# A change to a kernel

A Trainium2 kernel in raw Bass. Each change is traced through the code before it is run; then its result is given, and at the end why.

## The inputs

From the reference program:

~~~python
kernel_name = 'mk_seq_preln_d1_jaxref_r8_3629d3'
~~~

The reference program's inputs, by name, type and shape:

~~~text
L0_attn_x: float32 [8, 512, 128]
L0_attn_norm_w: float32 [128]
L0_attn_W_in: float32 [512, 128]
L0_attn_conv_w: float32 [256, 1, 4]
L0_attn_conv_b: float32 [256]
L0_attn_W_dt: float32 [256, 256]
L0_attn_b_dt: float32 [256]
L0_attn_W_B: float32 [16, 256]
L0_attn_W_C: float32 [16, 256]
L0_attn_A_log: float32 [256, 16]
L0_attn_D_param: float32 [256]
L0_attn_W_out: float32 [128, 256]
L0_attn_residual_scale: float32 []
L0_ffn_Wg: float32 [128, 16]
L0_ffn_w1: float32 [16, 128, 512]
L0_ffn_w2: float32 [16, 512, 128]
~~~

## The kernel

This version passes the check below. Parts that the changes do not touch are left out, as marked.

~~~python
from contextlib import ExitStack
import concourse.bass as bass
from concourse import mybir
ALU = mybir.AluOpType
ACT = mybir.ActivationFunctionType
AX_X = mybir.AxisListType.X
F32 = mybir.dt.float32
BF16 = mybir.dt.bfloat16
I32 = mybir.dt.int32
P = 128
SEG = 10
SLOT = SEG + 1
SPW = 6
WIN = SPW * SEG
COLS = WIN + 1
TAPS = 4
GRID = WIN + TAPS
# ... lines 18 to 23 stand in the diff
    eng.wait_ge(sem, n)
def mamba_moe(nc, x, norm_w, W_in, conv_w, conv_b, W_dt, b_dt, W_B, W_C, A_log, D_param, W_out,
              residual_scale, Wg, w1, w2, out):
    B, T, DM = x.shape
    DI, NST = A_log.shape
    E, _, F = w1.shape
    H = DI // P
    RH = NST * B
    ROWS = H * RH
    NSEG = (T + SEG - 1) // SEG
    NWIN = (NSEG + SPW - 1) // SPW
    TILES = B * GRID // P
# ... lines 36 to 43 left out
    with ExitStack() as ctx:
        def sb(name, shape, dt=F32):
            return ctx.enter_context(nc.sbuf_tensor(name, shape, dt))
        def sem(name):
            return ctx.enter_context(nc.semaphore(name))
# ... lines 49 to 53 left out
        xx_d = dram("xx_d", (NWIN, P, TILES * DM))
        x1_d = dram("x1_d", (TOK, DM))
        h2_d = dram("h2_d", (TOK, DM))
        lg_d = dram("lg_d", (TOK, E))
# ... lines 58 to 64 stand in the diff
        conv_c = sb("conv_c", [P, H, TAPS])
        cbh = sb("cbh", [P, H])
        bdt = sb("bdt", [P, H])
        dpar = sb("dpar", [P, H])
        asc = sb("asc", [P, H, NST])
# ... lines 70 to 79 stand in the diff
        tri = sb("tri", [P, P])
        iota_i = sb("iota_i", [P, E], I32)
# ... lines 82 to 84 left out
        z = sb("z", [P, H * NST * B * WIN])
        dA = sb("dA", [P, RING, ROWS * SLOT])
# ... lines 87 to 96 stand in the diff
        xnT = sb("xnT", [P, B, GRID])
        bst = sb("bst", [P, TILES, 6])
# ... lines 99 to 105 left out
        thx = sb("thx", [P, H, B * COLS])
        xc = sb("xc", [P, H, B * COLS])
        sgn = sb("sgn", [P, H, B * COLS])
        sgc = sb("sgc", [P, H, B * COLS])
        dtb = sb("dtb", [P, H, B * COLS])
        u = sb("u", [P, H, B * COLS])
        dxc = sb("dxc", [P, H, B * COLS])
        bcraw = sb("bcraw", [P, B * COLS])
# ... lines 114 to 116 left out
        cs = sb("cs", [P, B * COLS], BF16)
        yg = sb("yg", [P, H, B, GRID])
        h2b = sb("h2b", [P, TILES, DM])
        h2T = sb("h2T", [P, TILES, P])
# ... lines 121 to 128 stand in the diff
            return t[:, r, :].rearrange("p (r c) -> p r c", c=SLOT)
        def bank(k):
            return ps[:, k, :]
        def bankc(k):
            return ps[:, k, 0:B * COLS]
# ... lines 134 to 137 left out
        ld_w = sem("ld_w"); ld_bc = sem("ld_bc"); ld_x = sem("ld_x"); ld_xx = sem("ld_xx")
        ld_bb = [sem(f"ld_bb{r}") for r in range(RING)]; ld_b0 = sem("ld_b0")
        st_pad = sem("st_pad"); st_b = sem("st_b"); st_b0 = sem("st_b0"); st_xx = sem("st_xx")
        st_x1 = sem("st_x1"); st_lg = sem("st_lg"); st_zero = sem("st_zero")
        const_pool = sem("const_pool"); const_dve = sem("const_dve"); asc_s = sem("asc_s")
        taps_ready = sem("taps_ready"); wtr_done = sem("wtr_done"); w_ready = sem("w_ready")
        rs_s = sem("rs_s"); fin_s = sem("fin_s"); iom_s = sem("iom_s")
        ln_stat = sem("ln_stat"); ln_small = sem("ln_small"); xn_ready = sem("xn_ready")
# ... lines 146 to 159 stand in the diff
        op_done = sem("op_done"); x1_done = sem("x1_done"); st2_done = sem("st2_done")
        rstd2_done = sem("rstd2_done"); h2_ready = sem("h2_ready"); h2T_done = sem("h2T_done")
        h2T_ready = sem("h2T_ready"); lg_done = sem("lg_done"); lg_ready = sem("lg_ready")
        stat_step = sem("stat_step"); stat2_step = sem("stat2_step")
        N_WLOAD = 11
        LAST_SEGS = NSEG - SPW * (NWIN - 1)
# ... lines 166 to 186 left out
        ld_lg = sem("ld_lg"); ld_h2 = sem("ld_h2"); ld_x1 = sem("ld_x1")
        ld_we = [sem(f"ld_we{k}") for k in range(WR)]
        ld_xe = [sem(f"ld_xe{k}") for k in range(WR)]
        rt = sem("rt"); ex_done = sem("ex_done"); pre_mm = sem("pre_mm")
        idx_ready = sem("idx_ready"); scattered = sem("scattered")
        xeT_done = sem("xeT_done"); xeT_ready = sem("xeT_ready"); up_done = sem("up_done")
        relu_a = sem("relu_a"); relu_b = sem("relu_b"); down_done = sem("down_done")
        eo_ready = sem("eo_ready"); st_eo = [sem(f"st_eo{q}") for q in range(2)]
        gathered = [sem(f"gathered{k}") for k in range(4)]
        fin_done = sem("fin_done"); st_out = sem("st_out")
# ... lines 197 to 392 left out
        def _(sp):
# ... lines 394 to 419 left out
            sp.dma_start(disp_d.rearrange("(p k) m -> p k m", p=P),
                         zeros[:].unsqueeze(1).to_broadcast([P, NT, P])).then_inc(st_zero, 16)
            def store_xx(v):
                sp.wait_ge(xn_ready, v + 1)
                sp.dma_start(xx_d[bass.ds(v, 1)].rearrange("o p c -> p (o c)"),
                             xx[:].rearrange("p i m -> p (i m)")).then_inc(st_xx, 16)
            def store_b(v):
                sp.wait_ge(bsb_ready, v + 1)
                sp.dma_start(b_d[bass.ds(v, 1)].rearrange("o s n c -> (o n) s c"),
                             bsb[32:32 + NST].rearrange("p s b t -> p s (b t)")).then_inc(st_b, 16)
                sp.wait_ge(st_b, 16 * (v + 1))
            def spread_b(w, s, first=False):
                S = SPW * w + s
                at_least(sp, bm_done, 2 * (S - RING + 1))
                sp.dma_start(bb[:, s % RING, :],
                             b_d[bass.ds(w, 1), s].rearrange("o n c -> o (n c)")
                             .to_broadcast([P, NST * BS])).then_inc(ld_bb[s % RING], 16)
            def load_x(v):
                sp.wait_ge(xT_done, v)
                for q in range(2):
                    src = xpad[bass.ds(WIN * v - 3 + q * T, (TILES - 1) * 2 * T + GRID), :]
                    src = bass.AP(tensor=src.tensor, offset=src.offset,
                                  ap=[[DM, GRID], [2 * T * DM, TILES], [1, DM]])
                    sp.dma_start(xt[q * GRID:(q + 1) * GRID, :, :], src).then_inc(ld_x, 16)
# ... lines 444 to 449 left out
            def store_out(o, n):
                sp.wait_ge(h2_ready, o + 1)
                for buf, dst in ((xxr, x1_d), (h2b, h2_d)):
                    for q in range(2):
# ... lines 454 to 456 left out
                        sp.dma_start(d, buf[q * GRID + 3:q * GRID + 3 + n, :, :]).then_inc(st_x1, 16)
            def store_lg(o, n):
                sp.wait_ge(lg_ready, o + 1)
                for q in range(2):
# ... lines 461 to 463 left out
                    sp.dma_start(d, lgb[q * GRID + 3:q * GRID + 3 + n, :, :]).then_inc(st_lg, 16)
# ... lines 465 to 468 left out
            sp.dma_start(b0_d, b0s[32:32 + NST, :]).then_inc(st_b0, 16)
            sp.wait_ge(st_b0, 16)
            sp.dma_start(b0b[:].rearrange("p n b -> p (n b)"),
                         b0_d.rearrange("(o n) b -> o (n b)", o=1).to_broadcast([P, NST * B])).then_inc(ld_b0, 16)
# ... lines 473 to 478 left out
            def iteration(w, prep, ln, out_, nseg):
                for s in range(nseg):
                    if s == 0 and out_:
                        load_xx(w - 1)
                    if s == 1 and out_ == 2:
# ... lines 484 to 499 stand in the diff
                iteration(w, True, 2, 2, SPW)
            iteration(NWIN - 3, True, 1, 2, SPW)
            iteration(NWIN - 2, True, 0, 2, SPW)
            iteration(NWIN - 1, False, 0, 2, LAST_SEGS)
# ... lines 504 to 507 left out
            sp.wait_ge(st_x1, 64 * NWIN)
            sp.wait_ge(st_lg, 32 * NWIN)
# ... lines 510 to 512 left out
        def _(pool):
            pool.memset(ident[:], 0.0).then_inc(const_pool, 1)
# ... lines 515 to 518 left out
            for k, off in enumerate((0, 64, 96)):
                pool.affine_select(out=sel[:], in_=sel[:], compare_op=ALU.not_equal, fill=1.0, base=-off,
                                   pattern=[[-1, NST], [0, P]], channel_multiplier=1).then_inc(const_pool, 1)
# ... lines 522 to 528 left out
            def ln_pool(v):
                pool.wait_ge(ln_stat, v + 1)
                n = [0]
                def step(ins):
                    n[0] += 1
                    ins.then_inc(ln_small, 1)
                    pool.wait_ge(ln_small, LNK * v + n[0])
                rstd, q, q2, q3, r2, r12, a1 = (lnp[:, k, :] for k in range(7))
                step(pool.tensor_tensor(rstd, ve[:], neghalf_e[:], ALU.pow))
                step(pool.tensor_tensor(q, rstd, rstd, ALU.mult))
                step(pool.tensor_tensor(q2, q, mv[:, :, 1], ALU.mult))
                step(pool.tensor_tensor(q3, q2, eps_rms[:], ALU.add))
                step(pool.tensor_tensor(r2, q3, neghalf_e[:], ALU.pow))
                step(pool.tensor_tensor(r12, rstd, r2, ALU.mult))
                step(pool.tensor_tensor(a1, rstd, ones4[:], ALU.add))
                step(pool.tensor_tensor(q, mv[:, :, 0], rstd, ALU.mult))
            def make_u(v):
                pool.wait_ge(dt_step, 2 * (v + 1))
# ... lines 547 to 552 stand in the diff
                pool.wait_ge(ld_bb[s % RING], 16 * (SPW // RING * w + s // RING + 1))
                at_least(pool, y_done, S - RING + 1)
                us = cols(u, hf)[:, :, SEG * s + 1:SEG * s + 1 + SEG]
                hr = rows(h, s % RING)
                for k in range(4):
                    n0, nn = k * NST // 4, NST // 4
                    o = hr[:, hf * RH + n0 * B:hf * RH + (n0 + nn) * B, 1:SLOT]
                    ins = pool.tensor_tensor(
                        o.rearrange("p (n b) t -> p n b t", b=B),
                        us.unsqueeze(1).to_broadcast([P, nn, B, SEG]),
                        bb[:, s % RING, n0 * BS:(n0 + nn) * BS].rearrange("p (n b t) -> p n b t", b=B, t=SEG),
# ... lines 564 to 570 stand in the diff
            def out_pool(o):
                pool.wait_ge(st2_done, o + 1)
                pool.tensor_tensor(rstd2[:], ve2[:], neghalf_e[:], ALU.pow).then_inc(rstd2_done, 1)
# ... lines 574 to 579 stand in the diff
            for hf in range(H):
                pool.tensor_tensor(sqb[:, hf * RH:(hf + 1) * RH].rearrange("p (n b) -> p n b", b=B),
                                   cols(u, hf)[:, :, 0].unsqueeze(1).to_broadcast([P, NST, B]),
                                   b0b[:], ALU.mult).then_inc(pre_done, 1)
# ... lines 584 to 586 left out
            products(0, 1, 0)
# ... lines 588 to 603 stand in the diff
                        products(w, s + 2, 0)
                    elif prep:
                        products(w + 1, s + 2 - SPW, 0)
            iteration(0, True, 1, 0, SPW)
# ... lines 608 to 614 left out
        def _(act):
            act.wait_ge(ld_w, 16 * N_WLOAD)
            act.activation(asc[:], asc[:], ACT.Tanh, scale=0.1).then_inc(asc_s, 1)
            act.wait_ge(asc_s, 1)
            act.activation(asc[:], asc[:], ACT.Exp, scale=10.0).then_inc(asc_s, 1)
            act.wait_ge(asc_s, 2)
            act.mul(asc[:], asc[:], -1.0 / 16.0).then_inc(asc_s, 1)
            act.activation(rs[:], rs[:], ACT.Tanh, scale=0.5).then_inc(rs_s, 1)
            act.mul(cbh[:], cbh[:], 0.5).then_inc(asc_s, 1)
            act.wait_ge(asc_s, 4)
            def evac_xT(v):
                act.wait_ge(xT_done, v + 1)
                at_least(act, g_done, 2 * v)
                act.copy(xnT[:].rearrange("p b t -> p (b t)"), bank(B_XT)).then_inc(xnT_ready, 1)
            def decay(w, s):
                S = SPW * w + s
                act.wait_ge(tanh_done, w + 1)
                at_least(act, scan_done, S - RING + 1)
                act.activation(rows(dA, s % RING)[:, :, 1:SLOT], zall[:, :, SEG * s:SEG * (s + 1)],
                               ACT.Exp, scale=16.0).then_inc(exp_done, 1)
            def take_over(w):
                act.wait_ge(sg_made, 2 * (w + 1))
                at_least(act, yg_done, SPW * w)
                act.copy(sgc[:], sgn[:]).then_inc(sg_ready, 1)
                act.wait_ge(xc_ready, w + 1)
# ... lines 640 to 724 stand in the diff
            dve.memset(eps_rms[:], 1e-6)
            dve.memset(ones4[:], 1.0)
            dve.memset(guard8[:], 1e-8 / MAX_NORM)
            dve.memset(spb[:], -0.0505 * 0.5 / 0.0495)
            dve.memset(z[:, 14 * P:16 * P], 0.0).then_inc(const_dve, 1)
# ... lines 730 to 732 left out
            ins.then_inc(const_dve, 1)
            def ln_stats(v, src, b6, m2, e1, ready, count, step, done):
# ... lines 735 to 744 left out
                dve.tensor_scalar(e1[:], m2[:, :, 1], 1e-5, None, ALU.add).then_inc(done, 1)
            def ln_in(v):
                ln_stats(v, xt, bst, mv, ve, ld_x, 32 * (v + 1), stat_step, ln_stat)
            def ln_apply(v):
                dve.wait_ge(ln_small, 8 * (v + 1))
                at_least(dve, st_xx, 16 * v)
                for i in range(TILES):
                    dve.tensor_scalar(xx[:, i, :], xt[:, i, :], lnp[:, 6, i:i + 1], lnp[:, 1, i:i + 1],
                                      ALU.mult, ALU.subtract)
                for i in range(TILES):
                    ins = dve.tensor_scalar(xt[:, i, :], xt[:, i, :], mv[:, i, 0:1], lnp[:, 5, i:i + 1],
                                            ALU.subtract, ALU.mult)
                ins.then_inc(xn_ready, 1)
            def make_xc(v):
                for hf in range(H):
                    dve.wait_ge(x_read, 2 * v + hf + 1)
# ... lines 761 to 774 stand in the diff
                n = [0]
                def step(ins):
                    n[0] += 1
                    ins.then_inc(cs_step, 1)
                    dve.wait_ge(cs_step, 5 * v + n[0])
                step(dve.tensor_copy(cs[:], bcraw[:]))
                step(dve.tensor_tensor(bcraw[64:P], bcraw[64:P], cs[64:P], ALU.subtract))
# ... lines 782 to 799 stand in the diff
                dve.wait_ge(y_done, S + 1)
                dve.wait_ge(sg_ready, w + 1)
                if s == 0:
                    at_least(dve, op_done, w)
                dve.tensor_tensor(
                    yg[:].rearrange("p h b t -> p (h b) t")[:, :, 3 + SEG * s:3 + SEG * (s + 1)],
# ... lines 806 to 812 stand in the diff
                dve.wait_ge(h0_ready, S + 1)
                hs = h[:, s % RING, :]
                dve.tensor_tensor_scan(hs, dA[:, s % RING, :], hs, 0.0, ALU.mult, ALU.add).then_inc(scan_done, 1)
                dve.wait_ge(scan_done, S + 1)
                hr = rows(h, s % RING)
                hl = hr[:, :, SEG]
                if not last:
                    dve.tensor_tensor(sqb[:], hl, hl, ALU.mult).then_inc(sq_done, 1)
                if s > 0:
# ... lines 822 to 827 stand in the diff
                    m = h4[:, :, n0 * B:n1 * B, 0:SEG]
                    dve.tensor_tensor(m, m, ps[:, j, 0:(n1 - n0) * BS].rearrange("p (r t) -> p r t", t=SEG)
# ... lines 830 to 836 stand in the diff
            def add_out(o):
                dve.wait_ge(op_done, o + 1)
                dve.wait_ge(ld_xx, 16 * (o + 1))
                dve.scalar_tensor_tensor(out=xxr[:].rearrange("p i m -> p (i m)"), in0=bank(B_OUT), scalar=rs[:, 0:1],
                                         in1=xxr[:].rearrange("p i m -> p (i m)"), op0=ALU.mult,
                                         op1=ALU.add).then_inc(x1_done, 1)
            def out_stats(o):
                ln_stats(o, xxr, bst2, mv2, ve2, x1_done, o + 1, stat2_step, st2_done)
            def make_h2(o):
                dve.wait_ge(rstd2_done, o + 1)
                at_least(dve, st_x1, 64 * o)
                at_least(dve, h2T_done, o)
                for i in range(TILES):
# ... lines 850 to 859 stand in the diff
                dve.tensor_copy(lgb[:].rearrange("p i e -> p (i e)"), ps[:, B_LG, 0:TILES * E]).then_inc(lg_ready, 1)
# ... lines 861 to 867 left out
            dve.tensor_scalar(nat[:, 8:10, :], win_n[:, 2:4, :], 0.5, None, ALU.mult).then_inc(taps_ready, 1)
# ... lines 869 to 873 left out
            dve.tensor_copy(wT[:, 12:16, :].rearrange("p k c -> p (k c)"), ps[:, 3, :])
            dve.tensor_copy(wT[:, 16:18, :].rearrange("p k c -> p (k c)"), ps[:, 4, 0:2 * P]).then_inc(w_ready, 1)
            dve.wait_ge(rs_s, 1)
            dve.tensor_scalar(rs[:], rs[:], 0.25, 0.25, ALU.mult, ALU.add).then_inc(rs_s, 1)
# ... lines 878 to 921 stand in the diff
            with dve.Fori(3, NWIN - 2) as w:
                iteration(w, True, 1, 2, SPW)
# ... lines 924 to 935 stand in the diff
        def _(pe):
# ... lines 937 to 944 left out
            def turn_x(v):
                pe.wait_ge(xn_ready, v + 1)
                at_least(pe, bc_read, v)
                at_least(pe, bsb_ready, v)
                if isinstance(v, int) and v == 1:
                    pe.wait_ge(b0_ready, 1)
# ... lines 951 to 988 stand in the diff
                                        yg[:, hf].rearrange("p b t -> p (b t)")[:, i * P:(i + 1) * P],
                                        wT[:, 16 + hf, :], start=(hf == 0), stop=(hf == H - 1))
# ... lines 991 to 1015 stand in the diff
                pe.wait_ge(cs_step, 5 * (w + 1))
                n0, n1 = NCH[j]
                for n in range(n0, n1):
                    ins = pe.matmul(ps[:, j, (n - n0) * BS:(n - n0 + 1) * BS], sel[:, n, :],
# ... lines 1020 to 1022 left out
            def sum_states(w, s, j):
                S = SPW * w + s
                pe.wait_ge(cm_done, 3 * S + j + 1)
# ... lines 1026 to 1032 left out
            def add_dx(w, s):
                pe.wait_ge(dxc_ready, 2 * (w + 1))
                pe.matmul(ps[:, YB, 0:H * BS], ident[:],
                          dxc[:].rearrange("p h (b c) -> p (h b) c", c=COLS)[:, :, SEG * s:SEG * (s + 1)],
                          start=False, stop=True).then_inc(y_done, 1)
            pe.wait_ge(w_ready, 1)
# ... lines 1039 to 1089 stand in the diff
        'L0_attn_residual_scale', 'L0_ffn_Wg', 'L0_ffn_w1', 'L0_ffn_w2']
def kernel(**inputs):
# ... lines 1092 to 1108 left out
~~~

## The check

Each version is built for the chip and then run in the instruction-level simulator with its race detector on. The run must end, and the outputs must be finite and agree with the reference within bounds. A version can fail by a data race, a semaphore race, a deadlock, NaN or inf, wrong values, a read of memory that it has not written, or a refusal by the build. The simulator fills memory that was never written with NaN and refuses most reads of bytes that still belong to an earlier tile.

## Change 1, to the kernel above

~~~diff
--- before.py
+++ after.py
@@ -18,6 +18,7 @@
 RING = 3
 CAP_MISS = 65536.0
 MAX_NORM = 20.0
+E_MAX = 2.0 ** 57
 def at_least(eng, sem, n):
     if isinstance(n, int) and n <= 0:
         return
@@ -58,7 +59,9 @@
         disp_d = dram("disp_d", (TOK, DM))
         eo_d = dram("eo_d", (TOK, DM))
         ident = sb("ident", [P, P])
-        norm_w8 = sb("norm_w8", [P, P])
+        ones_r = sb("ones_r", [B, P])
+        bound_w = sb("bound_w", [P, 1])
+        e_max = sb("e_max", [P, 1])
         zeros = sb("zeros", [P, P])
         sel = sb("sel", [P, NST, P], BF16)
         wT = sb("wT", [P, 18, P])
@@ -70,10 +73,10 @@
         nw = sb("nw", [P, 1])
         rs = sb("rs", [P, 1])
         wg_s = sb("wg_s", [P, E])
-        half_e = sb("half_e", [P, B])
+        half_e = sb("half_e", [B, 1])
         eps_rms = sb("eps_rms", [P, TILES])
         ones4 = sb("ones4", [P, TILES])
-        guard8 = sb("guard8", [P, B])
+        guard8 = sb("guard8", [B, 1])
         neghalf_e = sb("neghalf_e", [P, TILES])
         spb = sb("spb", [P, 1])
         pad = sb("pad", [P, 1])
@@ -87,10 +90,12 @@
         h = sb("h", [P, RING, ROWS * SLOT])
         bb = sb("bb", [P, RING, NST * BS])
         sqb = sb("sqb", [P, ROWS])
-        s8 = sb("s8", [P, B])
-        nrm8 = sb("nrm8", [P, B])
-        nrt8 = sb("nrt8", [P, B])
-        fac8 = sb("fac8", [P, B])
+        s_p = sb("s_p", [P, B])
+        s8 = sb("s8", [B, 1])
+        nrm8 = sb("nrm8", [B, 1])
+        nrt8 = sb("nrt8", [B, 1])
+        fac8 = sb("fac8", [B, 1])
+        fac_d = sb("fac_d", [B, B])
         xt = sb("xt", [P, TILES, DM])
         xx = sb("xx", [P, TILES, DM])
         xxr = sb("xxr", [P, TILES, DM])
@@ -121,8 +126,8 @@
         lgb = sb("lgb", [P, TILES, E])
         ps = ctx.enter_context(nc.psum_tensor("ps", [P, 8, 512], F32))
         YB, NB, P0, P1, P2 = 3, 4, 5, 6, 7
-        B_XH, B_G, B_DT = (P0, P2), (P0, P2), (P1, P0)
-        B_XT, B_BC, B_H2, B_OUT, B_LG = P2, P2, P0, P1, P1
+        B_XH = B_G = B_DT = (P0, P2)
+        B_XT = B_BC = B_H2 = B_OUT = B_LG = P1
         def cols(t, hf):
             return t[:, hf, :].rearrange("p (b c) -> p b c", b=B)
         def rows(t, r):
@@ -146,14 +151,15 @@
         xT_done = sem("xT_done"); xnT_ready = sem("xnT_ready")
         xh_done = sem("xh_done"); g_done = sem("g_done"); x_read = sem("x_read"); tg_done = sem("tg_done")
         xc_ready = sem("xc_ready"); sg_made = sem("sg_made")
-        dt_done = sem("dt_done"); bc_done = sem("bc_done"); dt_read = sem("dt_read")
-        ln_step = sem("ln_step"); sp_ready = sem("sp_ready"); dt_step = sem("dt_step")
+        dt_done = sem("dt_done"); bc_done = sem("bc_done"); dt_read = sem("dt_read"); e_capped = sem("e_capped")
+        ln_step = sem("ln_step"); dt_step = sem("dt_step")
         bc_read = sem("bc_read"); bsb_ready = sem("bsb_ready"); b0_ready = sem("b0_ready")
         cs_step = sem("cs_step"); u_done = sem("u_done")
         sg_ready = sem("sg_ready"); dxc_ready = sem("dxc_ready")
         tanh_done = sem("tanh_done")
         exp_done = sem("exp_done"); bm_done = sem("bm_done"); scan_done = sem("scan_done")
         sq_done = sem("sq_done"); nrm_done = sem("nrm_done"); red_done = sem("red_done")
+        s8_ready = sem("s8_ready"); fac_made = sem("fac_made"); fac_done = sem("fac_done")
         pow_done = sem("pow_done"); nrt_done = sem("nrt_done"); rec_done = sem("rec_done")
         h0_ready = sem("h0_ready"); cb_done = sem("cb_done"); cm_done = sem("cm_done")
         y_done = sem("y_done"); yg_done = sem("yg_done"); pre_done = sem("pre_done")
@@ -484,16 +490,16 @@
                         store_lg(w - 2, WIN)
                     if s == 3 and prep:
                         store_b(w + 1)
+                    if s == 4 and ln:
+                        store_xx(w + 2)
+                    if s == 4 and ln == 2:
+                        load_x(w + 3)
                     if s + RING < nseg:
                         spread_b(w, s + RING)
                     elif prep:
                         spread_b(w + 1, s + RING - SPW)
-                    if s == 5 and ln:
-                        store_xx(w + 2)
                     if s == nseg - 1 and out_:
                         store_out(w - 1, WIN)
-                    if s == 5 and ln == 2:
-                        load_x(w + 3)
             iteration(0, True, 2, 0, SPW)
             iteration(1, True, 2, 1, SPW)
             with sp.Fori(2, NWIN - 3) as w:
@@ -547,6 +553,11 @@
                 pool.wait_ge(xc_ready, v + 1)
                 at_least(pool, bm_done, 2 * SPW * v)
                 pool.tensor_tensor(u[:], dtb[:], xc[:], ALU.mult).then_inc(u_done, 1)
+            def cap_e(v):
+                for hf in range(H):
+                    pool.wait_ge(dt_read, 2 * v + hf + 1)
+                    pool.tensor_tensor(dtb[:, hf, :], dtb[:, hf, :], e_max[:].to_broadcast([P, B * COLS]),
+                                       ALU.min).then_inc(e_capped, 1)
             def products(w, s, hf):
                 S = SPW * w + s
                 pool.wait_ge(u_done, w + 1)
@@ -564,7 +575,7 @@
                         ALU.mult)
                 ins.then_inc(bm_done, 1)
             def root(k):
-                pool.wait_ge(red_done, k + 1)
+                pool.wait_ge(s8_ready, k + 1)
                 pool.tensor_tensor(nrm8[:], s8[:], half_e[:], ALU.pow).then_inc(pow_done, 1)
                 pool.wait_ge(pow_done, k + 1)
                 pool.tensor_tensor(nrt8[:], nrm8[:], guard8[:], ALU.add).then_inc(nrt_done, 1)
@@ -574,6 +585,7 @@
             pool.wait_ge(const_dve, 7)
             ln_pool(0)
             ln_pool(1)
+            cap_e(0)
             make_u(0)
             pool.wait_ge(u_done, 1)
             pool.wait_ge(ld_b0, 16)
@@ -588,16 +600,18 @@
             def iteration(w, prep, ln, out_, nseg):
                 for s in range(nseg):
                     S = SPW * w + s
+                    if s == 2 and prep:
+                        cap_e(w + 1)
                     if s + 1 < nseg:
                         products(w, s + 1, 1)
                     elif prep:
                         products(w + 1, 0, 1)
-                    if s == 2 and out_:
-                        out_pool(w - 1)
-                    if s == 3 and ln:
-                        ln_pool(w + 2)
                     if prep or s + 1 < nseg:
                         root(S + 1)
+                    if s == 2 and ln:
+                        ln_pool(w + 2)
+                    if s == 3 and out_:
+                        out_pool(w - 1)
                     if s == 4 and prep:
                         make_u(w + 1)
                     if s + 2 < nseg:
@@ -640,85 +654,102 @@
                 at_least(act, y_done, SPW * w)
                 for hf in range(H):
                     act.activation(dxc[:, hf, :], xc[:, hf, :], ACT.Copy, scale=dpar[:, hf:hf + 1]).then_inc(dxc_ready, 1)
-            def silu(v):
+            def silu_x(v):
+                at_least(act, u_done, v)
+                at_least(act, bc_done, v)
+                at_least(act, dxc_ready, 2 * v)
+                at_least(act, xc_ready, v)
                 for hf in range(H):
                     act.wait_ge(xh_done, 2 * v + hf + 1)
-                    if hf == 0:
-                        at_least(act, sp_ready, v)
-                        at_least(act, u_done, v)
-                        at_least(act, bc_done, v)
-                        at_least(act, dxc_ready, 2 * v)
                     act.activation(thx[:, hf, :], bankc(B_XH[hf]), ACT.Tanh, bias=cbh[:, hf:hf + 1])
                     act.activation(xc[:, hf, :], bankc(B_XH[hf]), ACT.Identity, bias=cbh[:, hf:hf + 1]).then_inc(x_read, 1)
-                at_least(act, sg_ready, v)
-                for hf in range(H):
-                    act.wait_ge(g_done, 2 * v + hf + 1)
-                    act.activation(sgn[:, hf, :], bankc(B_G[hf]), ACT.Tanh).then_inc(tg_done, 1)
-            def softplus(v):
-                at_least(act, u_done, v)
-                for hf in range(H):
-                    act.wait_ge(dt_done, 2 * v + hf + 1)
-                    act.activation(dtb[:, hf, :], bankc(B_DT[hf]), ACT.Abs, bias=bdt[:, hf:hf + 1])
-                    if hf == 0:
-                        act.wait_ge(xc_ready, v + 1)
-                    act.activation(thx[:, hf, :], bankc(B_DT[hf]), ACT.Relu, bias=bdt[:, hf:hf + 1]).then_inc(dt_read, 1)
+            def tanh_gate(v, hf):
+                act.wait_ge(g_done, 2 * v + hf + 1)
+                if hf == 0:
+                    at_least(act, sg_ready, v)
+                act.activation(sgn[:, hf, :], bankc(B_G[hf]), ACT.Tanh).then_inc(tg_done, 1)
+            def exp_dt(v, hf):
+                if hf == 0:
+                    at_least(act, u_done, v)
+                act.wait_ge(dt_done, 2 * v + hf + 1)
+                act.activation(dtb[:, hf, :], bankc(B_DT[hf]), ACT.Exp, bias=bdt[:, hf:hf + 1]).then_inc(dt_read, 1)
+            def evac_bc(v):
                 act.wait_ge(bc_done, v + 1)
-                at_least(act, cs_step, 5 * v)
-                act.copy(bcraw[:], bankc(B_BC)).then_inc(bc_read, 1)
                 at_least(act, st_b, 16 * v)
                 act.copy(bsb[32:32 + NST].rearrange("p s b t -> p b s t"),
                          ps[32:32 + NST, B_BC, 0:B * COLS].rearrange("p (b c) -> p b c", b=B)[:, :, 1:COLS]
                          .rearrange("p b (s t) -> p b s t", t=SEG)).then_inc(bsb_ready, 1)
+                at_least(act, cs_step, 5 * v)
+                act.copy(bcraw[:], bankc(B_BC)).then_inc(bc_read, 1)
                 if isinstance(v, int) and v == 0:
                     act.copy(b0s[32:32 + NST, :],
                              ps[32:32 + NST, B_BC, 0:B * COLS].rearrange("p (b c) -> p b c", b=B)[:, :, 0]).then_inc(b0_ready, 1)
-                act.wait_ge(dt_read, 2 * (v + 1))
-                act.activation(dtb[:], dtb[:], ACT.Exp, scale=-1.0).then_inc(ln_step, 1)
-                act.wait_ge(ln_step, 2 * v + 1)
+            def clamp_dt(v):
+                act.wait_ge(e_capped, 2 * (v + 1))
                 act.activation(dtb[:], dtb[:], ACT.Ln, bias=1.0).then_inc(ln_step, 1)
-            def clamp_dt(v):
-                act.wait_ge(sp_ready, v + 1)
+                act.wait_ge(ln_step, v + 1)
                 act.activation(dtb[:], dtb[:], ACT.Tanh, scale=0.5 / 0.0495, bias=spb[:, 0:1]).then_inc(dt_step, 1)
                 act.wait_ge(dt_step, 2 * v + 1)
                 act.activation(dtb[:], dtb[:], ACT.Copy, scale=0.0495 / 0.5, bias=0.0505).then_inc(dt_step, 1)
                 act.wait_ge(dt_step, 2 * (v + 1))
-            def decay_tanh(v):
+            def evac_h2T(o):
+                act.wait_ge(h2T_done, o + 1)
+                at_least(act, lg_done, o)
+                act.copy(h2T[:].rearrange("p i m -> p (i m)"), bank(B_H2)).then_inc(h2T_ready, 1)
+            def decay_tanh(v, between):
                 at_least(act, exp_done, SPW * v)
                 for hf in range(H):
                     for n in range(NST):
+                        if hf * NST + n in between:
+                            between[hf * NST + n]()
                         ins = act.activation(zrow[:, hf * NST + n], cols(dtb, hf)[:, :, 1:COLS], ACT.Tanh,
                                              scale=asc[:, hf, n:n + 1])
                 ins.then_inc(tanh_done, 1)
             evac_xT(0)
-            silu(0)
-            softplus(0)
+            silu_x(0)
+            for hf in range(H):
+                exp_dt(0, hf)
+            evac_bc(0)
             clamp_dt(0)
             act.wait_ge(wtr_done, 5)
-            decay_tanh(0)
-            def iteration(w, prep, nseg):
-                if prep:
-                    evac_xT(w + 1)
+            decay_tanh(0, {2: lambda: tanh_gate(0, 0), 4: lambda: tanh_gate(0, 1), 8: lambda: evac_xT(1)})
+            def iteration(w, prep, ln, out_, nseg):
                 for s in range(3):
                     decay(w, s)
                 take_over(w)
                 if prep:
-                    silu(w + 1)
+                    silu_x(w + 1)
                 decay(w, 3)
-                if prep:
-                    decay(w, 4)
-                    softplus(w + 1)
-                    decay(w, 5)
-                    clamp_dt(w + 1)
-                    decay_tanh(w + 1)
-            iteration(0, True, SPW)
-            with act.Fori(1, NWIN - 1) as w:
-                iteration(w, True, SPW)
-            iteration(NWIN - 1, False, LAST_SEGS)
+                if not prep:
+                    evac_h2T(w - 1)
+                    return
+                exp_dt(w + 1, 0)
+                decay(w, 4)
+                exp_dt(w + 1, 1)
+                decay(w, 5)
+                clamp_dt(w + 1)
+                between = {BC_ROW: lambda: evac_bc(w + 1), G_ROWS[0]: lambda: tanh_gate(w + 1, 0),
+                           G_ROWS[1]: lambda: tanh_gate(w + 1, 1)}
+                if ln:
+                    between[XT_ROW] = lambda: evac_xT(w + 2)
+                if out_:
+                    between[H2_ROW] = lambda: evac_h2T(w - 1)
+                decay_tanh(w + 1, between)
+            BC_ROW, G_ROWS, XT_ROW, H2_ROW = 2, (10, 14), 19, 29
+            iteration(0, True, True, False, SPW)
+            iteration(1, True, True, True, SPW)
+            with act.Fori(2, NWIN - 2) as w:
+                iteration(w, True, True, True, SPW)
+            iteration(NWIN - 2, True, False, True, SPW)
+            iteration(NWIN - 1, False, False, True, LAST_SEGS)
+            evac_h2T(NWIN - 1)
             act_tail(act)
         @block.vector
         def _(dve):
             dve.memset(xt[:], 0.0).then_inc(const_dve, 1)
-            dve.memset(norm_w8[:], 1.0 / MAX_NORM ** 2).then_inc(const_dve, 1)
+            dve.memset(bound_w[:], 1.0 / MAX_NORM ** 2).then_inc(const_dve, 1)
+            dve.memset(ones_r[:], 1.0)
+            dve.memset(e_max[:], E_MAX)
             dve.memset(zeros[:], 0.0).then_inc(const_dve, 1)
             dve.memset(half_e[:], 0.5).then_inc(const_dve, 1)
             dve.memset(neghalf_e[:], -0.5).then_inc(const_dve, 1)
@@ -761,14 +792,10 @@
                     ins = dve.scalar_tensor_tensor(out=xc[:, hf, :], in0=thx[:, hf, :], scalar=1.0,
                                                    in1=xc[:, hf, :], op0=ALU.add, op1=ALU.mult)
                 ins.then_inc(xc_ready, 1)
-                for hf in range(H):
-                    dve.wait_ge(tg_done, 2 * v + hf + 1)
-                    dve.scalar_tensor_tensor(out=sgn[:, hf, :], in0=sgn[:, hf, :], scalar=1.0,
-                                             in1=bankc(B_G[hf]), op0=ALU.add,
-                                             op1=ALU.mult).then_inc(sg_made, 1)
-            def add_softplus(v):
-                dve.wait_ge(ln_step, 2 * (v + 1))
-                dve.tensor_tensor(dtb[:], dtb[:], thx[:], ALU.add).then_inc(sp_ready, 1)
+            def make_gate(v, hf):
+                dve.wait_ge(tg_done, 2 * v + hf + 1)
+                dve.scalar_tensor_tensor(out=sgn[:, hf, :], in0=sgn[:, hf, :], scalar=1.0,
+                                         in1=bankc(B_G[hf]), op0=ALU.add, op1=ALU.mult).then_inc(sg_made, 1)
             def split_c(v):
                 dve.wait_ge(bc_read, v + 1)
                 at_least(dve, cb_done, 3 * SPW * v)
@@ -782,18 +809,24 @@
                 step(dve.tensor_copy(cs[64:P], bcraw[64:P]))
                 step(dve.tensor_tensor(bcraw[96:P], bcraw[96:P], cs[96:P], ALU.subtract))
                 step(dve.tensor_copy(cs[96:P], bcraw[96:P]))
-            def sum_norm(k):
+            def sum_squares(k):
+                dve.wait_ge(sq_done, k + 1)
+                dve.tensor_reduce(s_p[:], sqb[:].rearrange("p (r b) -> p b r", b=B), AX_X,
+                                  ALU.add).then_inc(red_done, 1)
+            def take_norm(k):
                 dve.wait_ge(nrm_done, k + 1)
-                dve.tensor_reduce(s8[:], ps[:, NB, 0:ROWS].rearrange("p (r b) -> p b r", b=B),
-                                  AX_X, ALU.add).then_inc(red_done, 1)
-            def restart(k, last, S_next, s_next):
+                dve.tensor_copy(s8[:], ps[0:B, NB, 0:1]).then_inc(s8_ready, 1)
+            def factor(k):
                 dve.wait_ge(nrt_done, k + 1)
                 dve.reciprocal(fac8[:], nrt8[:]).then_inc(rec_done, 1)
                 dve.wait_ge(rec_done, k + 1)
+                dve.tensor_scalar(fac_d[:], ident[0:B, 0:B], fac8[:, 0:1], None, ALU.mult).then_inc(fac_made, 1)
+            def restart(k, last, S_next, s_next):
+                dve.wait_ge(fac_done, k + 1)
                 at_least(dve, y_done, S_next - RING + 1)
                 dve.scalar_tensor_tensor(
                     out=rows(h, s_next % RING)[:, :, 0].rearrange("p (r b) -> p r b", b=B),
-                    in0=fac8[:].unsqueeze(1).to_broadcast([P, H * NST, B]), scalar=1.0,
+                    in0=ps[:, NB, 0:B].unsqueeze(1).to_broadcast([P, H * NST, B]), scalar=1.0,
                     in1=last.rearrange("p (r b) -> p r b", b=B), op0=ALU.min, op1=ALU.mult).then_inc(h0_ready, 1)
             def gate_y(w, s):
                 S = SPW * w + s
@@ -806,7 +839,7 @@
                     ps[:, YB, 0:H * BS].rearrange("p (r t) -> p r t", t=SEG),
                     sgc[:].rearrange("p h (b c) -> p (h b) c", c=COLS)[:, :, SEG * s:SEG * (s + 1)],
                     ALU.mult).then_inc(yg_done, 1)
-            def segment(w, s, last, extra):
+            def segment(w, s, last, early, extra):
                 S = SPW * w + s
                 dve.wait_ge(exp_done, S + 1)
                 dve.wait_ge(bm_done, 2 * (S + 1))
@@ -822,6 +855,9 @@
                     gate_y(w, s - 1)
                 elif not (isinstance(w, int) and w == 0):
                     gate_y(w - 1, SPW - 1)
+                if not last:
+                    sum_squares(S + 1)
+                early()
                 h4 = hr.rearrange("p (f r) t -> p f r t", f=H)
                 for j, (n0, n1) in enumerate(NCH):
                     dve.wait_ge(cb_done, 3 * S + j + 1)
@@ -830,7 +866,9 @@
                                       .unsqueeze(1).to_broadcast([P, H, (n1 - n0) * B, SEG]),
                                       ALU.mult).then_inc(cm_done, 1)
                     if j == 0 and not last:
-                        sum_norm(S + 1)
+                        take_norm(S + 1)
+                    if j == 1 and not last:
+                        factor(S + 1)
                 extra()
                 if not last:
                     restart(S + 1, hl, S + 1, s + 1)
@@ -850,10 +888,6 @@
                     ins = dve.tensor_scalar(h2b[:, i, :], xxr[:, i, :], mv2[:, i, 0:1], rstd2[:, i:i + 1],
                                             ALU.subtract, ALU.mult)
                 ins.then_inc(h2_ready, 1)
-            def evac_h2T(o):
-                dve.wait_ge(h2T_done, o + 1)
-                at_least(dve, lg_done, o)
-                dve.tensor_copy(h2T[:].rearrange("p i m -> p (i m)"), bank(B_H2)).then_inc(h2T_ready, 1)
             def evac_lg(o):
                 dve.wait_ge(lg_done, o + 1)
                 at_least(dve, st_lg, 32 * o)
@@ -878,44 +912,45 @@
             ln_apply(0)
             ln_in(1)
             make_xc(0)
-            add_softplus(0)
             split_c(0)
+            for hf in range(H):
+                make_gate(0, hf)
             ln_apply(1)
             dve.wait_ge(pre_done, 2)
             dve.tensor_copy(rows(h, 2)[:, :, 1], sqb[:]).then_inc(pre_done, 1)
             dve.wait_ge(pre_done, 3)
             h_first = rows(h, 2)[:, :, 1]
             dve.tensor_tensor(sqb[:], h_first, h_first, ALU.mult).then_inc(sq_done, 1)
-            sum_norm(0)
+            sum_squares(0)
+            take_norm(0)
+            factor(0)
             restart(0, h_first, 0, 0)
             def iteration(w, prep, ln, out_, nseg):
-                def extra(s):
+                def early(s):
+                    if s == 1 and prep:
+                        make_xc(w + 1)
+                    if s == 3 and ln:
+                        ln_apply(w + 2)
+                    if s == 4 and prep:
+                        make_gate(w + 1, 0)
+                    if s == 5 and prep:
+                        make_gate(w + 1, 1)
+                def late(s):
                     if s == 0:
                         if out_ == 2:
                             evac_lg(w - 2)
-                    if s == 1:
-                        if out_:
-                            add_out(w - 1)
-                        if prep:
-                            make_xc(w + 1)
-                        if out_:
-                            out_stats(w - 1)
-                    if s == 2:
-                        if prep:
-                            add_softplus(w + 1)
                         if ln:
                             ln_in(w + 2)
+                    if s == 1 and out_:
+                        add_out(w - 1)
+                    if s == 2 and out_:
+                        out_stats(w - 1)
                     if s == 3 and out_:
                         make_h2(w - 1)
-                    if s == 4:
-                        if prep:
-                            split_c(w + 1)
-                        if ln:
-                            ln_apply(w + 2)
-                    if s == 5 and out_:
-                        evac_h2T(w - 1)
+                    if s == 4 and prep:
+                        split_c(w + 1)
                 for s in range(nseg):
-                    segment(w, s, (not prep) and s == nseg - 1, lambda s=s: extra(s))
+                    segment(w, s, (not prep) and s == nseg - 1, lambda s=s: early(s), lambda s=s: late(s))
             iteration(0, True, 1, 0, SPW)
             iteration(1, True, 1, 1, SPW)
             iteration(2, True, 1, 2, SPW)
@@ -924,12 +959,10 @@
             iteration(NWIN - 2, True, 0, 2, SPW)
             iteration(NWIN - 1, False, 0, 2, LAST_SEGS)
             gate_y(NWIN - 1, LAST_SEGS - 1)
-            evac_h2T(NWIN - 2)
             evac_lg(NWIN - 2)
             add_out(NWIN - 1)
             out_stats(NWIN - 1)
             make_h2(NWIN - 1)
-            evac_h2T(NWIN - 1)
             evac_lg(NWIN - 1)
             dve_tail(dve)
         @block.tensor
@@ -951,38 +984,34 @@
                 for i in range(TILES):
                     ins = pe.transpose(ps[:, B_XT, i * P:(i + 1) * P], xt[:, i, :], ident[:])
                 ins.then_inc(xT_done, 1)
-            def project(v):
-                pe.wait_ge(xnT_ready, v + 1)
-                at_least(pe, h2T_ready, v - 2)
-                at_least(pe, dt_read, 2 * v)
-                for hf in range(H):
-                    for k in range(TAPS):
-                        ins = pe.matmul(bankc(B_XH[hf]), wT[:, hf * TAPS + k, :], xnT[:, :, k:k + COLS],
-                                        start=(k == 0), stop=(k == TAPS - 1))
-                    ins.then_inc(xh_done, 1)
-                for hf in range(H):
-                    pe.wait_ge(x_read, 2 * v + hf + 1)
-                    pe.matmul(bankc(B_G[hf]), wT[:, 8 + hf, :], xnT[:, :, 3:GRID],
-                              start=True, stop=True).then_inc(g_done, 1)
-            def project_dt(v):
+            def project_x(v, hf):
+                if hf == 0:
+                    pe.wait_ge(xnT_ready, v + 1)
+                at_least(pe, sg_made, 2 * (v - 1) + hf + 1)
+                for k in range(TAPS):
+                    ins = pe.matmul(bankc(B_XH[hf]), wT[:, hf * TAPS + k, :], xnT[:, :, k:k + COLS],
+                                    start=(k == 0), stop=(k == TAPS - 1))
+                ins.then_inc(xh_done, 1)
+            def project_gate(v, hf):
+                pe.wait_ge(dt_read, 2 * v + hf + 1)
+                pe.matmul(bankc(B_G[hf]), wT[:, 8 + hf, :], xnT[:, :, 3:GRID],
+                          start=True, stop=True).then_inc(g_done, 1)
+            def project_dt(v, hf):
                 pe.wait_ge(xc_ready, v + 1)
+                for ih in range(H):
+                    ins = pe.matmul(bankc(B_DT[hf]), wT[:, 10 + hf * H + ih, :], xc[:, ih, :],
+                                    start=(ih == 0), stop=(ih == H - 1))
+                ins.then_inc(dt_done, 1)
+            def project_bc(v):
                 at_least(pe, x1_done, v - 1)
-                for jh in range(H):
-                    if jh == 1:
-                        pe.wait_ge(sg_made, 2 * v + 1)
-                    for ih in range(H):
-                        ins = pe.matmul(bankc(B_DT[jh]), wT[:, 10 + jh * H + ih, :], xc[:, ih, :],
-                                        start=(ih == 0), stop=(ih == H - 1))
-                    ins.then_inc(dt_done, 1)
-                pe.wait_ge(sg_made, 2 * v + 2)
                 for ih in range(H):
                     ins = pe.matmul(bankc(B_BC), wT[:, 14 + ih, :], xc[:, ih, :], start=(ih == 0), stop=(ih == H - 1))
                 ins.then_inc(bc_done, 1)
             def project_out(o):
                 pe.wait_ge(yg_done, NSEG if last_window(o) else SPW * (o + 1))
                 at_least(pe, lg_ready, o)
-                if not last_window(o):
-                    pe.wait_ge(dt_read, 2 * (o + 1) + 1)
+                if isinstance(o, int) and o == 0:
+                    pe.wait_ge(xnT_ready, 3)
                 for i in range(TILES):
                     for hf in range(H):
                         ins = pe.matmul(ps[:, B_OUT, i * P:(i + 1) * P],
@@ -991,25 +1020,25 @@
                 ins.then_inc(op_done, 1)
             def last_window(o):
                 return isinstance(o, int) and o == NWIN - 1
-            def turn_h2(o, v):
+            def turn_h2(o, used):
                 pe.wait_ge(h2_ready, o + 1)
-                if v is not None:
-                    pe.wait_ge(dt_read, 2 * v + 2)
+                if used is not None:
+                    pe.wait_ge(*used)
                 for i in range(TILES):
                     ins = pe.transpose(ps[:, B_H2, i * P:(i + 1) * P], h2b[:, i, :], ident[:])
                 ins.then_inc(h2T_done, 1)
-            def route(o, v):
+            def route(o):
                 pe.wait_ge(h2T_ready, o + 1)
-                if v is not None:
-                    pe.wait_ge(dt_read, 2 * v + 1)
-                pe.wait_ge(x1_done, o + 1)
                 for i in range(TILES):
                     ins = pe.matmul(ps[:, B_LG, i * E:(i + 1) * E], h2T[:, i, :], wg_s[:], start=True, stop=True)
                 ins.then_inc(lg_done, 1)
-            def norm_mm(k):
-                pe.wait_ge(sq_done, k + 1)
-                at_least(pe, red_done, k)
-                pe.matmul(ps[:, NB, 0:ROWS], norm_w8[:], sqb[:], start=True, stop=True).then_inc(nrm_done, 1)
+            def norm_sum(k):
+                pe.wait_ge(red_done, k + 1)
+                at_least(pe, h0_ready, k)
+                pe.matmul(ps[0:B, NB, 0:1], s_p[:], bound_w[:], start=True, stop=True).then_inc(nrm_done, 1)
+            def norm_spread(k):
+                pe.wait_ge(fac_made, k + 1)
+                pe.matmul(ps[:, NB, 0:B], ones_r[:], fac_d[:], start=True, stop=True).then_inc(fac_done, 1)
             def spread_c(w, s, j):
                 S = SPW * w + s
                 at_least(pe, cm_done, 3 * (S - 1) + j + 1)
@@ -1039,51 +1068,70 @@
             pe.wait_ge(const_dve, 7)
             turn_x(0)
             pe.wait_ge(asc_s, 4)
-            project(0)
-            project_dt(0)
+            for hf in range(H):
+                project_x(0, hf)
+            for hf in range(H):
+                project_dt(0, hf)
+            project_bc(0)
+            for hf in range(H):
+                project_gate(0, hf)
             pe.wait_ge(const_pool, 6)
             for j in range(3):
                 spread_c(0, 0, j)
             turn_x(1)
-            norm_mm(0)
+            norm_sum(0)
+            norm_spread(0)
+            for hf in range(H):
+                project_x(1, hf)
             def iteration(w, prep, ln, out_, nseg):
-                v = w + 1 if prep else None
                 for s in range(nseg):
                     S = SPW * w + s
                     last = (not prep) and s == nseg - 1
                     if not last:
-                        norm_mm(S + 1)
+                        norm_sum(S + 1)
+                    if prep:
+                        if s == 1:
+                            project_dt(w + 1, 0)
+                        if s == 2:
+                            project_bc(w + 1)
+                        if s == 3:
+                            project_gate(w + 1, 1)
+                    if s == 5 and out_:
+                        route(w - 1)
                     for j in range(3):
                         if s + 1 < nseg:
                             spread_c(w, s + 1, j)
                         elif prep:
                             spread_c(w + 1, 0, j)
                         sum_states(w, s, j)
+                        if j == 0:
+                            if not last:
+                                norm_spread(S + 1)
+                            if s == 0 and out_:
+                                project_out(w - 1)
+                            if s == 1 and prep:
+                                project_dt(w + 1, 1)
                     add_dx(w, s)
-                    if out_ and s == 0:
-                        project_out(w - 1)
-                    if prep:
-                        if s == 0:
-                            project(w + 1)
-                        if s == 1:
-                            project_dt(w + 1)
-                    if out_:
-                        if s == (4 if prep else 3):
-                            turn_h2(w - 1, v)
-                        if s == 5:
-                            route(w - 1, v)
-                    if ln and s == 5:
+                    if s == 2 and prep:
+                        project_gate(w + 1, 0)
+                    if s == 3 and ln:
                         turn_x(w + 2)
+                    if out_ and s == (4 if prep else 3):
+                        turn_h2(w - 1, (xnT_ready, w + 3) if ln else (bc_read, w + 2) if prep else None)
+                    if s == 4 and ln:
+                        project_x(w + 2, 0)
+                    if s == 5 and ln:
+                        project_x(w + 2, 1)
             iteration(0, True, 1, 0, SPW)
             iteration(1, True, 1, 1, SPW)
             with pe.Fori(2, NWIN - 2) as w:
                 iteration(w, True, 1, 1, SPW)
             iteration(NWIN - 2, True, 0, 1, SPW)
             iteration(NWIN - 1, False, 0, 1, LAST_SEGS)
-            route(NWIN - 2, None)
+            route(NWIN - 2)
             project_out(NWIN - 1)
             turn_h2(NWIN - 1, None)
-            route(NWIN - 1, None)
+            route(NWIN - 1)
             pe_tail(pe)
 _INS = ['L0_attn_x', 'L0_attn_norm_w', 'L0_attn_W_in', 'L0_attn_conv_w', 'L0_attn_conv_b', 'L0_attn_W_dt',
         'L0_attn_b_dt', 'L0_attn_W_B', 'L0_attn_W_C', 'L0_attn_A_log', 'L0_attn_D_param', 'L0_attn_W_out',
~~~

### Trace

1. Hunks in order.
- `E_MAX` is added. `ones_r`, `bound_w`, `e_max`, `s_p` and `fac_d` are new. `half_e`, `guard8`, `s8`, `nrm8`, `nrt8` and `fac8` shrink to [B,1].
- XH, G and DT share banks (P0,P2). XT, BC, H2, OUT and LG share P1.
- Semaphores `e_capped`, `s8_ready`, `fac_made` and `fac_done` are added; `sp_ready` goes.
- SP: `store_xx` and `load_x` move to s=4.
- Pool: `cap_e` is added, `root` waits `s8_ready`, and `ln_pool` and `out_pool` move.
- ACT: softplus becomes Exp, cap, Ln. Gate, BC, XT and H2 evacuations sit between tanh rows.
- DVE: the norm is split in four, `early`/`late` hooks are added, and `evac_h2T` leaves.
- PE: projections are split and reordered, and `norm_sum`/`norm_spread` are added.

2. New constants: who writes them before the first read? `bound_w` increments `const_dve`. `ones_r` and `e_max` carry no increment, but DVE runs them before the `zeros` memset that does. Pool and PE wait `const_dve` 7, still the count of increments. `ident` in `factor(0)` is Pool-written; DVE first waits `nrt_done` 1, which Pool signals much later. Closed.

3. Norm arithmetic. TILES*P fills one 512 bank, so TILES=4 and B=8. `norm_sum` is s_p[128,8].T @ bound_w[128,1] = [8,1] in partitions 0:8, the sum of squares over 400. The root gives norm/20, plus 5e-10. `fac_d` is diag(fac); ones_r[8,128].T @ fac_d[8,8] gives fac[b] on all 128 partitions. `restart` takes min with 1 and multiplies. Its only PSUM tensor input is `in0`; the Trainium skill's PSUM page allows one such input. Off-diagonal 0*fac is 0, because fac is at most 2e9. Values agree with the old form.

4. Can bank NB or the small buffers be overrun? `norm_sum(k)` waits `h0_ready` k, so restart(k-1) has read NB. `norm_spread(k)` waits `fac_made`, which follows `take_norm`. `s_p` for k+1 follows `nrm_done` k+1; `s8` follows Pool's `nrt_done`; `fac_d` follows `fac_done`. The pointer read of `fac8` waits `rec_done`. Each reuse is ordered.

5. Bank P1 through a middle trip w=5.
- `project_out(4)` at s=0 waits `lg_ready` 4, which `evac_lg(3)` gives in late(0).
- `project_bc(6)` at s=2 waits `x1_done` 5, from `add_out(4)` in late(1).
- `turn_x(7)` at s=3 waits `bc_read` 7 and `bsb_ready` 7.
- `turn_h2(4)` waits `xnT_ready` 8.
- `route(4)` waits `h2T_ready` 5, and `project_out(5)` waits `lg_ready` 5.

Every writer follows the last reader. First trips: `project_bc(1)` has no x1 wait, but PE already passed `xnT_ready` 2 in `project_x(1,0)`. `project_out(0)` carries the extra `xnT_ready` 3 wait for XT(2).

6. P1 at the end. At w=NWIN-2, `turn_h2` waits `bc_read` w+2, the later of the two steady evacuations. At NWIN-1, `turn_h2` waits `h2_ready`, which follows `add_out(NWIN-2)`. After the loop, `route(NWIN-2)`, `evac_lg(NWIN-2)`, `project_out(NWIN-1)`, `add_out`, `turn_h2`, `evac_h2T`, `route` form one chain. Counts close.

7. Banks P0/P2. `project_dt(v,·)` waits `xc_ready` v+1, which follows both `x_read` values. `project_gate(v,hf)` waits `dt_read` 2v+hf+1. `project_x(v,hf)` waits `sg_made` 2(v-1)+hf+1, after both tanh and DVE read that bank. While DVE reads P0 in `make_gate(·,0)`, ACT reads P2 for half 1: different banks, so the bank-collision rule is not touched.

8. SBUF reuse after dropped waits. `silu_x(v)` waits `xc_ready` v (thx read), `u_done` v, `bc_done` v (PE has finished DT and BC reads of xc) and `dxc_ready` 2v. `exp_dt(v,0)` waits `u_done` v; the older tanh reads of `dtb` are covered by ACT's own wait for `tanh_done` v in `decay`. `cap_e` waits `dt_read`, Ln waits `e_capped` 2(v+1), Tanh waits `ln_step` v+1. `evac_xT(v)` waits `g_done` 2v, last reader of `xnT`. `tanh_gate` waits `sg_ready`. Closed.

9. Deadlock, w=5, cross waits. Pool at s=2 blocks in `cap_e(6)` before root(33). That needs `exp_dt(6,1)`, behind decay(5,4), needing `scan_done` 32: segments 5.0 and 5.1. It also needs `project_dt(6,1)`, after sum_states(5,1,0). Nothing there depends on root(33). PE at the end of s=3 blocks in `turn_x(7)` on ACT row 2, behind decay(5,5): `scan_done` 33, segment 2. DVE early(3) `ln_apply(7)` needs `ln_pool(7)`, queued in Pool s=2 after root(33), whose input comes in segment 2. DVE early(4) needs the row-10 tanh and PE's gate at s=2.

10. PE s=4: row 19 `evac_xT(7)` waits `turn_x(7)`, already issued, and `h2_ready` 5 comes from late(3) after `out_pool(4)` behind root(34), fed in segment 3. PE s=5: `route(4)` waits row 29, which waits `turn_h2(4)` and `lg_done` 4, given by `route(3)` a window earlier. DVE late(4) `split_c(6)` waits `cb_done` 108, issued in PE s=4 before `turn_h2`. SP s=4 `load_x(8)` waits `xT_done` 8, independent of the later spread. At s=0, `project_out` waits late(0), but `norm_spread` precedes it, and late(0) precedes restart. No cycle.

11. Prologue. Could `make_gate(0,·)` ahead of `ln_apply(1)` lock? Tanh rows 2 and 4 need `g_done`, issued by PE before `turn_x(1)`; row 8 `evac_xT(1)` follows. `clamp_dt(0)` needs `cap_e(0)`, behind `ln_pool(1)`, behind `ln_in(1)`, which precedes `make_xc(0)`. Opens. `ln_in(2)` in late(0) needs load 2, which lies in omitted SP lines; steady loads start at 3, consistent with it.

12. `h_first` lies in slot 2. products(0,2,0) has no useful `y_done` wait, yet Pool runs root(1) first, and `s8_ready` 2 follows restart(0). Closed. Softplus as ln(1+min(exp,2^57)) followed by a saturating tanh clamp keeps values finite after the cap. SBUF growth is slight, since `norm_w8` leaves.

13. Forecast: no fault found. The riskiest new access is the five-way use of P1, above all `turn_h2` after `turn_x`; the wait `(xnT_ready, w + 3)` closes it. The residual doubt is a cycle through omitted lines.

Verdict before the run: it passes the check (chance of passing: 83 in 100).

### Result

The version was refused by the build.

~~~text
AssertionError: tensor_tensor on nc.gpsimd: min with in0 dt.float32, in1 dt.float32 and out dt.float32 has no Pool-engine datapath: with a floating-point out the Pool engine runs only pow, or add, subtract and mult on floating-point inputs (neuron-cc: NCC_IBIR766 "the Pool engine only supports pow/add/subtract/mult for float TensorTensor", or NCC_IXCG966 / NCC_IXCG083 when in0 is a 32- or 64-bit integer); use nc.vector.tensor_tensor
  line 1154, in kernel: mamba_moe(nc, *args)
  line 518, in mamba_moe: @block.gpsimd
  line 588, in _: cap_e(0)
  line 559, in cap_e: pool.tensor_tensor(dtb[:, hf, :], dtb[:, hf, :], e_max[:].to_broadcast([P, B * COLS]),
~~~

## Trying a fix

The build refuses `min` in a `tensor_tensor` on `nc.gpsimd`: with a floating-point output, Pool runs only pow, add, subtract and mult in that call. The first call reached is `cap_e(0)`, whose `pool.tensor_tensor` takes float32 `dtb` and `e_max` with `ALU.min`. Change 1 added it; `cap_e(w + 1)` makes the same call. The other printed Pool arithmetic on floats uses pow, add and mult. A repair must supply the cap between `exp_dt` and the Ln, with two `e_capped` increments per window. The vector engine has `min`. Its place there must come after `make_xc(v)`, which feeds `project_dt`, and before `make_gate(v, 0)`, whose Tanh follows `clamp_dt(v)` on ACT. The end of segment 2 lies between them; in the prologue, so does the line before `split_c(0)`.

~~~diff
--- before.py
+++ after.py
@@ -62,5 +62,4 @@
         ones_r = sb("ones_r", [B, P])
         bound_w = sb("bound_w", [P, 1])
-        e_max = sb("e_max", [P, 1])
         zeros = sb("zeros", [P, P])
         sel = sb("sel", [P, NST, P], BF16)
@@ -554,9 +553,4 @@
                 at_least(pool, bm_done, 2 * SPW * v)
                 pool.tensor_tensor(u[:], dtb[:], xc[:], ALU.mult).then_inc(u_done, 1)
-            def cap_e(v):
-                for hf in range(H):
-                    pool.wait_ge(dt_read, 2 * v + hf + 1)
-                    pool.tensor_tensor(dtb[:, hf, :], dtb[:, hf, :], e_max[:].to_broadcast([P, B * COLS]),
-                                       ALU.min).then_inc(e_capped, 1)
             def products(w, s, hf):
                 S = SPW * w + s
@@ -586,5 +580,4 @@
             ln_pool(0)
             ln_pool(1)
-            cap_e(0)
             make_u(0)
             pool.wait_ge(u_done, 1)
@@ -601,6 +594,4 @@
                 for s in range(nseg):
                     S = SPW * w + s
-                    if s == 2 and prep:
-                        cap_e(w + 1)
                     if s + 1 < nseg:
                         products(w, s + 1, 1)
@@ -750,5 +741,4 @@
             dve.memset(bound_w[:], 1.0 / MAX_NORM ** 2).then_inc(const_dve, 1)
             dve.memset(ones_r[:], 1.0)
-            dve.memset(e_max[:], E_MAX)
             dve.memset(zeros[:], 0.0).then_inc(const_dve, 1)
             dve.memset(half_e[:], 0.5).then_inc(const_dve, 1)
@@ -797,4 +787,8 @@
                 dve.scalar_tensor_tensor(out=sgn[:, hf, :], in0=sgn[:, hf, :], scalar=1.0,
                                          in1=bankc(B_G[hf]), op0=ALU.add, op1=ALU.mult).then_inc(sg_made, 1)
+            def cap_e(v):
+                for hf in range(H):
+                    dve.wait_ge(dt_read, 2 * v + hf + 1)
+                    dve.tensor_scalar(dtb[:, hf, :], dtb[:, hf, :], E_MAX, None, ALU.min).then_inc(e_capped, 1)
             def split_c(v):
                 dve.wait_ge(bc_read, v + 1)
@@ -913,4 +907,5 @@
             ln_in(1)
             make_xc(0)
+            cap_e(0)
             split_c(0)
             for hf in range(H):
@@ -944,4 +939,6 @@
                     if s == 1 and out_:
                         add_out(w - 1)
+                    if s == 2 and prep:
+                        cap_e(w + 1)
                     if s == 2 and out_:
                         out_stats(w - 1)
~~~

The vector engine now takes the minimum with an immediate, so the refused call is gone and `e_max` with it. Each window still gives two `e_capped` increments. The new wait in `late(2)` needs `exp_dt(w + 1, 1)`, behind `decay(w, 4)`, which needs only the scans of segments 0 and 1, and `project_dt`, issued in segment 1. No cycle follows. The remaining risk is a second fault in the ACT, vector and tensor blocks, which the refused build had not reached. Chance of passing: 80 in 100.

The patched version passed the check.

The run confirms that the refused call was the fault and that no second one lay behind it for this check; the patched version was not run on a chip. The patch cures the fault. It gives up the cap's place on Pool: the vector engine now waits itself for `dt_read` before `restart` of segment 3, which in change 1 came behind the same wait through Pool's `root`. `early(3)`, ahead of `ln_apply`, would also precede `make_gate(w + 1, 0)`.

## Why change 1 failed

The deciding rule comes from the build: Pool has a short list of operations for a floating-point `tensor_tensor`, and a minimum is outside it. The types come from the default `F32` of `sb`; the operand values and the broadcast play no part. Before the change the softplus used Abs, Relu, Exp and Ln on ACT and an add on the vector engine, so Pool was asked for no minimum.

On a chip. The build refuses this version, so no program exists and nothing reaches a chip.

The trace in hindsight. Steps 2, 8, 9, 11 and 12 each passed over the faulty call without asking whether its operation is legal on Pool. Step 2 settled who writes `e_max`; steps 8, 9 and 11 settled the order around the cap; step 12 used "min(exp,2^57)" as arithmetic. The call's place on `pool` and its `ALU.min` were printed. The other printed Pool `tensor_tensor` calls use `pow`, `mult` and `add`, so this one alone brought a new operation, and that should have raised the question.

Step 13 named the shared P1 bank as the riskiest access, while the obstacle was a check of the operation at build. Its "no fault found" was false. The P1 order of steps 5 and 10 holds, and the patched version keeps it. Step 9's block of Pool in `cap_e(6)` is gone there: the vector engine waits at the end of segment 2 instead, and the scans that step counted, segments 0 and 1, are still enough.

To carry over. When a change adds a `tensor_tensor` on Pool with a floating-point output, check that its operation is `pow`, or is `add`, `subtract` or `mult` on floating-point inputs, before tracing its order. A `min` with a constant bound passed here on the vector engine, as `tensor_scalar` with an immediate.
